# A change to a kernel

A Trainium2 kernel in raw Bass. Each change is traced through the code before it is run; then its result is given, and at the end why.

## The inputs

From the reference program:

~~~python
kernel_name = 'mk_audio_tower_d1_tok_audfeat1024_r4_93ba7c'
~~~

The reference program's inputs, by name, type and shape:

~~~text
x: float32 [32, 375, 256]
L0_tok_conv_w: float32 [256, 256, 2]
L0_tok_conv_b: float32 [256]
L0_tok_ln_gamma: float32 [256]
L0_tok_ln_beta: float32 [256]
L0_attn_W_q: float32 [256, 256]
L0_attn_W_k: float32 [256, 256]
L0_attn_W_v: float32 [256, 256]
L0_attn_W_o: float32 [256, 256]
L0_attn_W_down_kv: float32 [256, 64]
L0_attn_W_up_k: float32 [64, 256]
L0_attn_W_up_v: float32 [64, 256]
L0_ffn_gate_w: float32 [16, 256]
L0_ffn_Wg: float32 [16, 1024, 256]
L0_ffn_Wu: float32 [16, 1024, 256]
L0_ffn_Wd: float32 [16, 256, 1024]
L0_ffn_Sg: float32 [512, 256]
L0_ffn_Su: float32 [512, 256]
L0_ffn_Sd: float32 [256, 512]
~~~

## The kernel

This version passes the check below. Parts that the changes do not touch are left out, as marked.

~~~python
import numpy as np
import concourse.bass as bass
from concourse import mybir
from contextlib import ExitStack
F32, F16, I32 = mybir.dt.float32, mybir.dt.float16, mybir.dt.int32
ALU = mybir.AluOpType
ACT = mybir.ActivationFunctionType
AX = mybir.AxisListType
B, S, D = 32, 188, 256
HT = S // 2
TILES = 2 * B
T = B * S
NH, HD = 16, 16
E, CAP = 16, 2 * T // 16
FF, SF = 4 * D, 2 * D
DL = 64
ROW = D + E
WSCALE = 64.0
# ... lines 19 to 21 left out
CG = 4
CH = T // 8
NJ = CH // HT
SLOT_A, SLOT_B = 24, 32
SLOT_TILES = 6
# ... lines 27 to 37 left out
QE = 4
QC = QE * 64
HP = NH // 2
NS = 12
LEAD = 18
KR = 3 * HD
CW = 3 * 128
HS = CW // 2
TAIL = S - 128
MW = HP + 64
C_ID, C_ONES, C_LOW, C_DECAY = 0, 128, 256, 384
# ... lines 49 to 59 left out
class Chain:
    def __init__(self, eng, sem):
        self.eng, self.sem, self.base, self.n = eng, sem, 0, 0
# ... lines 63 to 68 left out
    def wait(self):
        self.eng.wait_ge(self.sem, self.base + self.n)
    def enter(self, i, per):
        self.start, self.per, self.n = self.base + self.n, per, 0
# ... lines 73 to 76 left out
def build(nc, x_t, conv_w, conv_b, gamma, beta, wq, wk_t, wv_t, wo, w_down, w_up_k, w_up_v, gate, s_g, s_u, s_d,
# ... lines 78 to 80 left out
    q_dram, k_dram = (nc.dram_tensor(f"{n}_halves", (B, 2, 2, 128, S), F16) for n in ("q", "k"))
    o_dram = nc.dram_tensor("weighed", (4, 128, S), F32)
    r_dram = nc.dram_tensor("inverse_sums", (NH, S), F32)
    ctx = ExitStack()
    with ctx:
# ... lines 86 to 90 left out
        bank = [PSUM[:, 512 * i:512 * (i + 1)] for i in range(8)]
        C = sb("constants", [128, C_ALL])
        ident = C[:, C_ID:C_ID + 128]
        H = sb("hidden", [128, TILES, D])
# ... lines 95 to 125 left out
        at2 = Place()
        QD, KD = ([at2(HP * CW, F16) for _ in range(2)] for _ in range(2))
        assert at2.at <= W_ALL
        at2.at = W_ALL
# ... lines 130 to 132 left out
        XTH, XTL = ([at2(2 * S, F16) for _ in range(2)] for _ in range(2))
        XF, QF, KF, VF = at2(2 * S), at2(2 * S), at2(2 * S), at2(2 * D)
        QS, KS2 = at2(4 * S, F16), at2(4 * S, F16)
        QX, KX = ([at2(HP * S, F16) for _ in range(2)] for _ in range(2))
        MAX = [at2(2 * HP + MW) for _ in range(2)]
        SC = [at2(S) for _ in range(4)]
        PT = at2(NS * S)
        OS = [at2(4 * S) for _ in range(2)]
        OD, RD, ON = at2(2 * S), at2(2 * S), at2(2 * S)
        SUMS, RS = at2(47), at2(47)
        OTH, OTL = at2(2 * S, F16), at2(2 * S, F16)
        AGGR2 = at2(4)
# ... lines 145 to 151 stand in the diff
        XR = [at3(2 * D) for _ in range(RING)]
        SCT = [Place(prep + (2 + j) * 2 * D)(CHUNK) for j in range(2)]
        PSC = at3(TILES * E)
        LT = [at3(CHUNK), Place(prep + 2 * D)(CHUNK)]
        LMAX, LSUM, LINV = ([at3(E) for _ in range(2)] for _ in range(3))
        SD2 = at3(TILES)
        XR += [Place(at3.at + i * 2 * D)(2 * D) for i in range(2)]
        A16, B16 = (Place(at3.at + i * CH)(8 * 128, F16) for i in range(2))
# ... lines 160 to 174 left out
        IDX = sb("slot_tokens", [128, E, SLOT_TILES], I32)
# ... lines 176 to 180 left out
        XG = [Place(4136)(SLOT_TILES * ROW), at6(SLOT_TILES * ROW)]
# ... lines 182 to 185 left out
        at6.at = 4136 + SLOT_TILES * ROW
# ... lines 187 to 193 left out
        def meet(eng):
            eng.drain().then_inc(engines_met, 1)
            met[id(eng)] = met.get(id(eng), 0) + 5
            eng.wait_ge(engines_met, met[id(eng)])
# ... lines 198 to 209 left out
        s_done, scaled, st_done, multiplied, shifted, exp_done, weighed = (
            sem(n) for n in ("scores_done", "max_done", "turned_scores_done", "multiplied", "max_taken", "exp_done", "weighed"))
        mt_done, mth_ready, mt_ready = sem("max_turned"), sem("max_hi_ready"), sem("max_lo_ready")
        xn_ready, xt_done, xf_ready, xtl_ready = (sem(n) for n in ("xn_ready", "xt_done", "xf_ready", "xtl_ready"))
        xth_ready, qh_ready, kh_ready = sem("xth_ready"), sem("qh_ready"), sem("kh_ready")
        q_done, qf_ready, ql_ready, k_done, kf_ready, kl_ready = (
            sem(n) for n in ("q_done", "qf_ready", "ql_ready", "k_done", "kf_ready", "kl_ready"))
        v_done, vf_ready, v_ready = sem("v_done"), sem("vf_ready"), sem("v_ready")
        os_ready, sums_inverse, on_ready, oth_ready, otl_ready, y_done, y_added, dve2 = (
            sem(n) for n in ("os_ready", "sums_inverse", "on_ready", "oth_ready", "otl_ready", "y_done", "y_added", "dve2"))
        q_out, k_out, o_out, od_in, sums_in, rs_out, rd_in = (
            sem(n) for n in ("q_out", "k_out", "o_out", "od_in", "sums_in", "rs_out", "rd_in"))
        s_in, st_in = [sem("s_in0"), sem("s_in1")], [sem("st_in0"), sem("st_in1")]
# ... lines 223 to 229 stand in the diff
            if not isinstance(count, int) or count > 0:
                eng.wait_ge(sem_, count)
        def ahead(b, par, j, lag):
            return b + (j + lag) // NS, (par + (j + lag) // NS) % 2, (j + lag) % NS
        def tiles_of(i):
            return [(u, (2 * i + u) // 3, (2 * i + u) % 3) for u in range(2)]
# ... lines 236 to 247 stand in the diff
            body(1, 1, 1)
            with eng.Fori(1, B // 4 - 1) as i:
                body(2 * i, 0, 2)
                body(2 * i + 1, 1, 2)
            body(B // 2 - 2, 0, 3)
            body(B // 2 - 1, 1, 3)
# ... lines 254 to 297 left out
        def rows_ready(eng, b):
            pooled = on_pool(b)
            eng.wait_ge(row_ready[pooled], sum(on_pool(a) == pooled for a in range(b + 1)))
        def normal_rows(eng, tensor_scalar, b):
            if b >= XRING:
                eng.wait_ge(rt_done, b - XRING + 1)
                eng.wait_ge(row_out[b % XRING], 32 * (b // XRING))
# ... lines 305 to 311 left out
        def turned_batches(s, late):
            first = 4 * s + 2 + 2 * late
            return range(first, min(first + 2, B))
        def in_two(eng, dst, src, landed):
            for rows in (slice(0, 80), slice(80, HT)):
                eng.dma_start(dst[rows], src[rows]).then_inc(landed, 16)
        def row_slots_out(eng, slots_):
            for i in slots_:
                eng.wait_ge(row_out[i], 32 * len(range(i, B, XRING)))
        passed = sem("waits_passed")
        def hold(eng):
            eng.sem_inc(passed, 1)
        @block.sync
        def _(sp):
            sp.dma_start(C[:, :], const).then_inc(const_in, 16)
            for dst, src in ((WKT, wk_t), (WVT, wv_t), (WDN, w_down)):
                sp.dma_start(dst.rearrange("p (c n) -> p c n", c=2), src.rearrange("(c p) n -> p c n", p=128)).then_inc(fold_in, 16)
            sp.dma_start(WUK[0:DL, :], w_up_k).then_inc(fold_in, 16)
            sp.dma_start(WUV[0:DL, :], w_up_v).then_inc(fold_in, 16)
            sp.dma_start(WS[:, W_CONV:W_Q].rearrange("p (c n) -> p c n", c=4), conv_w.rearrange("(c p) n -> p c n", p=128)).then_inc(conv_w_in, 16)
            for dst, src in ((BIAS, conv_b), (GAM, gamma), (BET, beta)):
                sp.dma_start(dst, src.rearrange("(a n) -> a n", a=1).broadcast_to((128, D))).then_inc(bias_in, 16)
            for j in range(RING):
                sp.dma_start(XS[j], x_t[j, :, :]).then_inc(x_in[j], 16)
            for o, src, c in ((W_Q, wq, 2), (W_O, wo, 2)):
                sp.dma_start(WS[:, o:o + 512].rearrange("p (c n) -> p c n", c=c), src.rearrange("(c p) n -> p c n", p=128)).then_inc(weights_in, 16)
            sp.dma_start(WS[:, W_GATE:W_SG].rearrange("p (c n) -> p c n", c=2), gate.rearrange("(c p) n -> p c n", p=128)).then_inc(weights_in, 16)
            for o, src, c in ((W_SG, s_g, 2), (W_SU, s_u, 2), (W_SD, s_d, 4)):
                sp.dma_start(WS[:, o:o + 1024].rearrange("p (c n) -> p c n", c=c), src.rearrange("(c p) n -> p c n", p=128)).then_inc(weights_in, 16)
# ... lines 341 to 349 left out
            for par in range(2):
                sp.dma_start(MT[par], blank[:, 0:HS]).then_inc(blanks_in, 16)
            for i in range(4, B // RING):
                load_x(i)
                for par in range(2):
                    v = (*QD, *KD, *V)[2 * (i - 4) + par] if i < 7 else None
# ... lines 356 to 372 stand in the diff
                    hold(sp)
                    sp.dma_start(dram[c, :, :, :, :].rearrange("l c p n -> p (l c) n"), halves.rearrange("p (m n) -> p m n", m=4)).then_inc(landed, 16)
            def spread_halves(b, par):
                c = b + 2
                if valid(c):
                    if isinstance(c, int) and c < 2:
                        sp.wait_ge(blanks_in, 16 * 9)
                    sp.wait_ge(q_out, 16 * c + 16)
# ... lines 381 to 401 stand in the diff
                    hold(sp)
                    at_least(sp, on_ready, c)
                    hold(sp)
                    heads = r_dram[:, :].rearrange("(j g) n -> g j n", g=4)
                    for g in range(4):
                        sp.dma_start(RD[64 * (g % 2):64 * (g % 2) + 64, g // 2 * S:(g // 2 + 1) * S],
                                     heads[g].unsqueeze(1).broadcast_to((4, HD, S))).then_inc(rd_in, 16)
                write(k_dram, b + 3, KS2, kl_ready, k_out)
# ... lines 410 to 448 left out
            def load(e, i):
                src = (e_g, e_u, e_d)[i]
                sp.dma_start(WST[:, i * 2048:(i + 1) * 2048], src[e, :, :]).then_inc(w_in[i], 16)
# ... lines 452 to 464 left out
        def _(pool):
            nc.gpsimd.memset(BROW, 0.0).then_inc(rows_set, 1)
            nc.gpsimd.memset(ONE16, 1.0).then_inc(rows_set, 1)
            def add_beta(g, par):
                pool.wait_ge(scale_done, CG * g + CG)
                tiles_ = bass.ts(g, CG) if not isinstance(g, int) else slice(CG * g, CG * g + CG)
                nc.gpsimd.tensor_tensor(H[0:HT, tiles_, :], LN[par][0:HT, :].rearrange("p (t n) -> p t n", t=CG),
                                        BET[0:HT, :].unsqueeze(1).broadcast_to((HT, CG, D)), ALU.add).then_inc(bet_done, 1)
# ... lines 473 to 484 left out
            def low(dst, src, hi, src_ready, c, ready):
                if valid(c):
                    pool.wait_ge(src_ready, c + 1)
                    nc.gpsimd.tensor_tensor(dst, src, hi, ALU.subtract).then_inc(ready, 1)
            def heads_out(c, par):
                if valid(c):
                    pool.wait_ge(os_ready, 4 * c + 4)
                    hold(pool)
                    nc.gpsimd.dma_start(SUMS[0:64, :], OS[par][HD:128:32, :].rearrange("j (g q n) -> j g q n", g=4, q=4)).then_inc(sums_in, 16)
                    nc.gpsimd.dma_start(o_dram[:, :, :].rearrange("g p n -> p g n"), OS[par].rearrange("p (g n) -> p g n", g=4)).then_inc(o_out, 16)
            def dense_heads(c):
                if valid(c):
                    pool.wait_ge(o_out, 16 * c + 16)
                    at_least(pool, on_ready, c)
                    hold(pool)
                    heads = o_dram[:, :, :].rearrange("g (j r) n -> (g j) r n", r=32)
                    for i in range(2):
                        nc.gpsimd.dma_start(OD[:, i * S:(i + 1) * S], heads[8 * i:8 * i + 8, 0:HD, :]).then_inc(od_in, 16)
            def divide(c):
                if valid(c):
                    pool.wait_ge(od_in, 32 * c + 32)
                    pool.wait_ge(rd_in, 64 * c + 64)
                    at_least(pool, otl_ready, c)
                    nc.gpsimd.tensor_tensor(ON, OD, RD, ALU.mult).then_inc(on_ready, 1)
                    pool.wait_ge(on_ready, c + 1)
                    at_least(pool, y_done, c)
# ... lines 511 to 523 stand in the diff
                pool.wait_ge(ready_in, count)
                nc.gpsimd.tensor_tensor(dst, f, hi, ALU.subtract).then_inc(ready, 1)
            pool.wait_ge(rstd2_done, 1)
            for b in range(XRING):
                if on_pool(b):
                    normal_rows(pool, nc.gpsimd.tensor_scalar, b)
            for s in range(STEPS):
# ... lines 531 to 535 left out
                if s == FIRST:
                    pool.wait_ge(rt_done, B)
# ... lines 538 to 552 left out
            def gather(par, m):
                n = slot_rows(m)
                nc.gpsimd.indirect_dma_start(
                    XG[par][0:n, m * ROW:(m + 1) * ROW], None, xtab[:, :],
                    bass.IndirectOffsetOnAxis(ap=IDXG[par][0:n, m:m + 1], axis=0)).then_inc(xg_in[par], 16)
# ... lines 558 to 611 left out
        def _(act):
            def copy(dst, src, scale=1.0):
                return nc.scalar.activation(dst, src, ACT.Copy, scale=scale)
            act.wait_ge(m1_done, 1)
            copy(M1[0:DL, :], bank[0][0:DL, 0:256]).then_inc(m1_copied, 1)
            for i in range(2):
                act.wait_ge(fold_done, i + 1)
                copy(WS[:, W_K + 512 * i:W_K + 512 * (i + 1)], bank[2 + i][:, :]).then_inc(fold_copied, 1)
            act.wait_ge(half_added, 4)
            copy(WH[:, W_CONV:W_Q], WS[:, W_CONV:W_Q], WSCALE).then_inc(hi_done, 1)
# ... lines 622 to 624 left out
            copy(BHI[32:33, :], BIAS[32:33, :], WSCALE).then_inc(hi_done, 1)
            def high_input(b, j):
# ... lines 627 to 629 left out
                copy(XH[j], XS[j]).then_inc(xh_ready, 1)
            def conv_group(g, par, age):
# ... lines 632 to 640 left out
                if age == 0:
                    act.wait_ge(weights_in, 16 * 6)
                    copy(WH[:, W_Q:W_GATE], WS[:, W_Q:W_GATE], WSCALE).then_inc(hi_done, 1)
                if age == 1:
                    copy(WH[:, W_GATE:], WS[:, W_GATE:], WSCALE).then_inc(hi_done, 1)
# ... lines 646 to 652 left out
            def exponential(b, par, n):
                c, cpar, i = ahead(b, par, n, -1)
                if valid(c):
                    act.wait_ge(shifted, NS * c + i + 1)
                    at_least(act, weighed, 4 * c + i // 3 - 1)
                    nc.scalar.activation(PT[:, i % 6 * 2 * S:(i % 6 + 1) * 2 * S], TB[i % 3], ACT.Exp).then_inc(exp_done, 1)
            def evacuate(full, from_, c, done, ready):
                if valid(c):
                    act.wait_ge(done, c + 1)
                    copy(full, from_[:, 0:2 * S]).then_inc(ready, 1)
            def high(hi, full, c, in_place, ready, stored=None):
                if valid(c):
                    act.wait_ge(in_place, c + 1)
                    if stored is not None:
                        at_least(act, stored, 16 * c)
                    copy(hi, full).then_inc(ready, 1)
            def x_norm(c):
# ... lines 670 to 672 left out
                    act.wait_ge(xt_done, c)
                hold(act)
                for qt in range(2):
                    t = 2 * c + qt
# ... lines 677 to 704 stand in the diff
                    for h2 in range(2):
                        copy(MT[par][32 * h2:32 * h2 + HP, :], XB[0:HP, h2 * HS:(h2 + 1) * HS], -1.0 / 16).then_inc(mth_ready, 1)
            def keep_heads(c, cpar, g):
                if valid(c):
                    act.wait_ge(weighed, 4 * c + g + 1)
                    if g == 0:
                        at_least(act, o_out, 16 * c - 16)
                        at_least(act, sums_in, 16 * c - 16)
                    copy(OS[cpar][:, g * S:(g + 1) * S], OB).then_inc(os_ready, 1)
# ... lines 714 to 744 stand in the diff
            def values_of_slots(q, n):
                act.wait_ge(hot_a, q + 1)
                ao = AO[q % 2][0:HT, :].rearrange("p (a j w) -> p a j w", a=SLOT_A, j=NJ)
                for j in range(2 * n, 2 * n + 2):
                    last = copy(ao[:, :, j], ao[:, :, j], C[0:HT, C_VAL + j:C_VAL + j + 1])
                last.then_inc(hot_row, 1)
            def high_rows(b):
                act.wait_ge(rt_done, b + 1)
                k, at = tokens(b)
                copy(TOKH[:, k, :, at], turned_rows(b)).then_inc(rth_ready, 1)
            high_rows(0)
            high_rows(1)
            for s in range(STEPS):
# ... lines 758 to 763 left out
                nc.scalar.activation(SGEL[s % 2], bank[2 * (s % 2)][:, 0:CHUNK], ACT.Gelu, scale=1.0 / WSCALE).then_inc(gel_ready, 1)
                if s in exp_steps:
                    for q in exp_steps[s]:
                        act.wait_ge(lsub_done, q + 1)
                        v = PSC[0:HT, q * 16 * E:(q + 1) * 16 * E]
                        nc.scalar.activation(v, v, ACT.Exp, scale=1.0 / WSCALE).then_inc(lexp_done, 1)
# ... lines 770 to 772 left out
                copy(SHH[k % 2][:, m * CHUNK:(m + 1) * CHUNK], SHF[m]).then_inc(hh_ready, 1)
                for b in turned_batches(s, 1):
                    high_rows(b)
                for q in quads_at(s, 0):
# ... lines 777 to 781 left out
                    copy(LT[q // 3], bank[quad_bank[q]][:, 0:CHUNK]).then_inc(lt_ready, 1)
                if s in (LOGITS + 2, LOGITS + 3):
# ... lines 784 to 786 left out
                    copy(SCT[i], bank[6 + i][:, 0:4 * HT]).then_inc(sct_ready, 1)
# ... lines 788 to 792 left out
            def high_weights(e, i, h, par):
                act.wait_ge(w_in[i], 16 * e + 16)
                c = slice((4 * i + h) * 512, (4 * i + h + 1) * 512)
                copy(WEH[par][:, c], WST[:, c], WSCALE).then_inc(wh_ready[i], 1)
            def high_tokens(e):
                for i in range(4):
                    act.wait_ge(xgt_done, 4 * e + i + 1)
                    c, t0, n = i % 2, 512 * (i // 2), (512, CAP - 512)[i // 2]
                    copy(XGH[:, c * CAP + t0:c * CAP + t0 + n], bank[6 + c][:, 0:n]).then_inc(xgh_ready, 1)
            def expert(e, par, first, last):
                for s in range(17):
                    if s < 16:
                        act.wait_ge(egu_done, 16 * e + s + 1)
                        act.wait_ge(ehf_ready, 16 * e + s + 1)
                        nc.scalar.activation(EGEL[s % 2], bank[2 * (s % 2)][:, 0:CHUNK], ACT.Gelu, scale=1.0 / WSCALE).then_inc(egel_ready, 1)
                    if s > 0:
                        n, m = (s - 1) // 8, (s - 1) % 8
                        act.wait_ge(ehf_ready, 16 * e + s + 2)
                        copy(HEH[:, m * CAP + n * CHUNK:m * CAP + (n + 1) * CHUNK], EHF[(s - 1) % RING]).then_inc(ehh_ready, 1)
# ... lines 812 to 822 left out
        def _(dve):
# ... lines 824 to 832 left out
            def low_weights(c0, c1, count):
                dve.wait_ge(hi_done, count)
                nc.vector.scalar_tensor_tensor(WL[:, c0:c1], WS[:, c0:c1], WSCALE, WH[:, c0:c1], ALU.mult, ALU.subtract).then_inc(lo_done, 1)
            low_weights(W_CONV, W_Q, 1)
            dve.wait_ge(hi_done, 2)
            nc.vector.scalar_tensor_tensor(BROW[32:33, :], BIAS[32:33, :], WSCALE, BHI[32:33, :], ALU.mult, ALU.subtract).then_inc(lo_done, 1)
# ... lines 839 to 898 left out
            for par in range(2):
                nc.vector.memset(MAX[par][:, 3 * HP:2 * HP + MW], 0.0).then_inc(cleared, 1)
            def low_max(c, par):
                if valid(c):
                    dve.wait_ge(mth_ready, 2 * c + 2)
                    for h2 in range(2):
                        p = 32 * h2
                        last = nc.vector.scalar_tensor_tensor(
                            MT[par][64 + p:64 + p + HP, :], XB[0:HP, h2 * HS:(h2 + 1) * HS], -1.0 / 16,
                            MT[par][p:p + HP, :], ALU.mult, ALU.subtract)
                    last.then_inc(mt_ready, 1)
# ... lines 910 to 914 left out
            def add_out(c):
                if valid(c):
                    dve.wait_ge(y_done, c + 1)
                    hold(dve)
                    both = H[0:HT, bass.ts(c, 2), :].rearrange("p t n -> p (t n)")
                    nc.vector.scalar_tensor_tensor(both, WB[0:HT, :], 1.0 / WSCALE, both, ALU.mult, ALU.add).then_inc(y_added, 1)
            def row_stats(c, qt):
                if valid(c):
                    dve.wait_ge(y_added, c + 1)
                    hold(dve)
                    nc.vector.bn_stats(STAT2[qt][0:HT, :], H[0:HT, 2 * c + qt, :]).then_inc(dve2, 1)
            def row_moments(c):
                if valid(c):
                    dve.wait_ge(dve2, 5 * c + 2)
                    hold(dve)
                    for qt in range(2):
                        nc.vector.bn_aggr(AGGR2[0:HT, 2 * qt:2 * qt + 2], STAT2[qt][0:HT, :]).then_inc(dve2, 1)
            def keep_moments(c):
                if valid(c):
                    dve.wait_ge(dve2, 5 * c + 4)
                    hold(dve)
                    nc.vector.tensor_copy(MV[0:HT, bass.ts(c, 2), :], hsplit(AGGR2[0:HT, :])).then_inc(dve2, 1)
            def row_max(b, par, n):
                c, cpar, i = ahead(b, par, n, LEAD - 1)
                if valid(c):
                    dve.wait_ge(s_done, NS * c + i + 1)
                    at_least(dve, scaled, NS * c + i - 1)
                    hold(dve)
                    for u, a, t in tiles_of(i):
                        last = nc.vector.tensor_tensor_reduce(
                            out=SC[i % 2 * 2 + u], in0=SB[i % 2][:, u * S:(u + 1) * S], in1=C[:, C_DECAY + t * S:C_DECAY + (t + 1) * S], scale=1.0,
                            scalar=-3e38, op0=ALU.mult, op1=ALU.max, accum_out=MAX[cpar][:, t * HP + a:t * HP + a + 1])
                    last.then_inc(scaled, 1)
            def times_decay(b, i):
                if valid(b):
                    dve.wait_ge(st_done, NS * b + i + 1)
                    at = C_DECAY + 2 * i % 3 * S
# ... lines 952 to 971 stand in the diff
            nc.vector.reciprocal(RSTD[0:HT, :, 0], SD2[0:HT, :]).then_inc(rstd2_done, 1)
            dve.wait_ge(rstd2_done, 1)
            def low_rows(b):
                dve.wait_ge(rth_ready, b + 1)
                k, at = tokens(b)
                nc.vector.tensor_tensor(TOKL[:, k, :, at], turned_rows(b), TOKH[:, k, :, at], ALU.subtract).then_inc(rtl_ready, 1)
            def logits_less_max(q):
# ... lines 979 to 984 left out
                nc.vector.tensor_tensor(exps, logits, most.unsqueeze(3).broadcast_to((HT, 4, 4, E)), ALU.subtract).then_inc(lsub_done, 1)
            def scores_of(q):
# ... lines 987 to 992 left out
                nc.vector.tensor_tensor(exps, exps, LINV[q % 2][0:HT, :].unsqueeze(2).broadcast_to((HT, 16, E)), ALU.mult).then_inc(score_ready, 1)
# ... lines 994 to 1028 left out
            def tokens_of_slots(half):
# ... lines 1030 to 1037 left out
                both = I32T.rearrange("p (q a) -> p q a", q=4)[:, 2 * half:2 * half + 2]
                step.link(nc.vector.tensor_reduce(both, offset.rearrange("p q c a -> p q a c"), AX.X, ALU.add))
            def list_half(half, experts_):
                for ei in experts_:
                    src = I32T[32 * ei:32 * ei + SLOT_B, :].rearrange("p (q m i) -> p q m i", m=SLOT_TILES, i=4)[:, 2 * half:2 * half + 2]
                    for i in range(4):
                        dst = IDX[32 * i:32 * i + 32, 8 * half:8 * half + 8, :].rearrange("p (q k) m -> p q k m", k=QE)[:, :, ei]
                        nc.vector.tensor_copy(dst, src[:, :, :, i]).then_inc(idx_listed, 1)
# ... lines 1046 to 1145 left out
            def low_tokens(e, par, steps):
# ... lines 1147 to 1153 left out
                rows = XG[par].rearrange("p (m n) -> p m n", n=ROW)[:, :, bass.ds(D + e, 1)]
                nc.vector.tensor_scalar(WT[par].unsqueeze(2), rows, 1.0 / (WSCALE * HSCALE), None, ALU.mult).then_inc(wt_ready, 1)
# ... lines 1156 to 1184 left out
        def _(pe):
            mm = nc.tensor.matmul
# ... lines 1187 to 1197 left out
            with pe.Fori(0, B // 4) as i:
                for par in range(2):
                    for j in range(2):
                        pe.wait_ge(xl_ready, 4 * i + 2 * par + j + 1)
                        xh, xl = XH[2 * par + j], XL[2 * par + j]
                        for qt in range(2):
                            t = 2 * j + qt
                            pe.wait_ge(gam_done, 2 * CG * i + CG * par + t + 1)
                            to = bank[CG * par + t][0:HT, 0:D]
                            mm(to, ONE16, BROW, start=True, stop=False)
                            n = 0
                            for c in range(4):
                                w = slice(W_CONV + c * D, W_CONV + (c + 1) * D)
                                x = slice(c * S + qt * HT, c * S + (qt + 1) * HT)
                                for a, w_ in split3(xh[:, x], xl[:, x], WH[:, w], WL[:, w]):
                                    last = mm(to, a, w_, start=False, stop=n == 11)
                                    n += 1
                            last.then_inc(conv_done, 1)
            meet(pe)
            def scores(b, par, n):
# ... lines 1218 to 1224 stand in the diff
                                  start=True, stop=True)
                    last.then_inc(s_done, 1)
            def take_max(b, par, n):
                c, cpar, i = ahead(b, par, n, -1)
                if valid(c):
# ... lines 1230 to 1233 left out
                    pe.wait_ge(multiplied, NS * c + i + 1)
                    for u, a, t in tiles_of(i):
                        last = mm(TB[i % 3][:, u * S:(u + 1) * S], block_tile(SEL, a, t), MT[cpar][:, 0:S],
                                  start=False, stop=True, skip_group_check=True)
                    last.then_inc(shifted, 1)
            def turned_scores(b, par, n):
# ... lines 1240 to 1246 stand in the diff
                                  QX[cpar][0:2 * KR, a * S:(a + 1) * S], start=u == 0, stop=False, skip_group_check=True)
                    last.then_inc(st_done, 1)
            def weigh(c, cpar, g):
                if not valid(c):
                    return
# ... lines 1252 to 1263 stand in the diff
                    n = 0
                    for k in range(2):
                        w = slice(w0 + k * D + g * 128, w0 + k * D + (g + 1) * 128)
                        x = slice(k * S, (k + 1) * S)
                        for w_, a in split3(WH[:, w], WL[:, w], XTH[par][:, x], XTL[par][:, x]):
                            last = mm(WB[:, g * S:(g + 1) * S], w_, a, start=n == 0, stop=n == 5)
# ... lines 1270 to 1285 stand in the diff
                    for k in range(2):
                        w = slice(W_O + k * D, W_O + (k + 1) * D)
                        x = slice(k * S + qt * HT, k * S + (qt + 1) * HT)
                        for a, w_ in split3(OTH[:, x], OTL[:, x], WH[:, w], WL[:, w]):
                            last = mm(WB[0:HT, qt * D:(qt + 1) * D], a, w_, start=n == 0, stop=n == 5)
                            n += 1
                last.then_inc(y_done, 1)
            def turn_x(c):
                for k in range(2):
                    for qt in range(2):
                        x = qt * D + k * 128
                        last = nc.tensor.transpose(XB[:, k * S + qt * HT:k * S + (qt + 1) * HT], XN[0:HT, x:x + 128], ident[0:HT, 0:HT])
                last.then_inc(xt_done, 1)
            def turn_max(c, par):
                for t in range(3):
                    last = nc.tensor.transpose(XB[0:MW, t * 128:(t + 1) * 128], MAX[par][:, t * HP:t * HP + MW], ident)
# ... lines 1302 to 1311 stand in the diff
                    project(b + 3, 1 - par, W_Q, q_done)
# ... lines 1313 to 1340 stand in the diff
                    if valid(b + 1):
                        pe.wait_ge(mt_ready, b + 2)
                    elif valid(b + 3):
                        pe.wait_ge(xf_ready, b + 4)
                    turn_x(b + 4)
            def batch(b, par):
                for n in range(NS):
# ... lines 1348 to 1394 left out
            def turned_logits(q):
                pe.wait_ge(rtl_ready, 8 * q + 8 if q < 2 else B)
# ... lines 1397 to 1410 left out
            def turn_scores(i):
                pe.wait_ge(score_ready, 2 * i + 2)
                pe.wait_ge(lsub_done, i + 3)
                for h in range(4):
                    at = (4 * i + h) * 8 * E
                    last = nc.tensor.transpose(bank[6 + i][:, h * HT:(h + 1) * HT], PSC[0:HT, at:at + 8 * E], ident[0:HT, 0:HT])
                last.then_inc(sct_done, 1)
            def hot_quarter(q):
# ... lines 1419 to 1421 left out
                for c in range(8):
                    to = slice(q % 2 * 8 * SLOT_A + c * SLOT_A, q % 2 * 8 * SLOT_A + (c + 1) * SLOT_A)
# ... lines 1424 to 1432 left out
            for s in range(STEPS):
# ... lines 1434 to 1449 left out
                if FIRST < s <= done:
                    pe.wait_ge(count_ready, s - FIRST)
                    mm(bank[7][:, 0:1], C[:, C_ONES:C_ONES + 128], COUNT, start=True, stop=True).then_inc(total_done, 1)
                if s == done + 2:
                    pe.wait_ge(slots, 2)
                    mm(bank[6][:, 0:1], C[:, C_ONES:C_ONES + 128], CGT, start=True, stop=True)
                    mm(bank[6][:, 1:2], C[:, C_LOW:C_LOW + 128], CEQ, start=True, stop=True).then_inc(gt_total, 1)
                if s == done + 5:
                    pe.wait_ge(slots, 9)
                    mm(bank[7][:, 0:1], C[:, C_LOW:C_LOW + 128], LASTC, start=True, stop=True).then_inc(offs_done, 1)
# ... lines 1460 to 1482 left out
            def expert(e, par, first, last_):
# ... lines 1484 to 1504 left out
                for m in range(SLOT_TILES):
                    rows = slot_rows(m)
# ... lines 1507 to 1524 left out
def constants():
# ... lines 1526 to 1531 left out
    for t in range(4):
        at = (t % 3 * 128 + p) % HS
        decay = np.exp(-0.01 * np.abs(at[:, None] - pos[None])) / 16 / WSCALE ** 2
        c[:, C_DECAY + t * S:C_DECAY + (t + 1) * S] = np.where(at[:, None] < S, decay, 0.0)
    c[:, C_VAL:C_VAL + 8] = p[:, None] + 1 + HT * np.arange(NJ)[None]
    c[:, C_BASE:C_BASE + 8] = CH * np.arange(8)[None] - 1
    c[:, C_BIT:C_BIT + 32] = 2.0 ** np.maximum(29 - np.arange(32), 0)
    c[:, C_EPS] = EPS
    c[:, C_EPS64] = EPS * WSCALE ** 2
    return c
def score_tables():
# ... lines 1543 to 1553 stand in the diff
    import concourse.bacc as bacc
    from concourse.bass_utils import run_bass_kernel_spmd
    a = np.asarray
    xp = np.pad(a(x), ((0, 0), (0, 1), (0, 0))).reshape(B, S, 4, 128).transpose(0, 3, 2, 1).reshape(B, 128, 4 * S)
# ... lines 1558 to 1567 stand in the diff
    }
    nc = bacc.Bacc("TRN2", target_bir_lowering=False, num_devices=1)
    data = {k: np.ascontiguousarray(a(v)) for k, v in data.items()}
    args = {k: nc.dram_tensor(k, v.shape, mybir.dt.from_np(v.dtype), kind="ExternalInput").ap() for k, v in data.items()}
    out = nc.dram_tensor("out", (T, D), F32, kind="ExternalOutput").ap()
    build(nc, **args, out=out)
    r = run_bass_kernel_spmd(nc, [data], core_ids=[0])
    return r.results[0]["out"].reshape(B, S, D)
~~~

## The check

Each version is built for the chip and then run in the instruction-level simulator with its race detector on. The run must end, and the outputs must be finite and agree with the reference within bounds. A version can fail by a data race, a semaphore race, a deadlock, NaN or inf, wrong values, a read of memory that it has not written, or a refusal by the build. The simulator fills memory that was never written with NaN and refuses most reads of bytes that still belong to an earlier tile. The race detector takes semaphore waits and drains, with what follows from them, as order. Queue order serves between TensorE's matmuls and transposes, except in the row-tile case below; on another engine it does not order a compute instruction's write after an earlier compute instruction's read, whatever the distance. It also counts as data races, when nothing orders them, two engines on one PSUM bank and 32-partition quadrant, reads included; two matmuls from different row tiles of one tiling mode into one bank and quadrant; and two Pool instructions in which different Q7 cores both read or both write the same 16 partitions, the cores being counted from each operand's start partition. A wait on an engine's compute instruction covers its earlier compute instructions. Most reads of SBUF or PSUM bytes last written under another tensor's name are refused, padding included.

## Change 1, to the kernel above

~~~diff
--- before.py
+++ after.py
@@ -145,7 +145,7 @@
         STAT2 = [at2(6) for _ in range(2)]
         at2.at = max(at2.at, at0.at)
         MT = [at2(HS, F16) for _ in range(2)]
-        V = [at2(3 * HP * 64) for _ in range(2)]
+        V = [at2(3 * HP * 32) for _ in range(2)]
         at3 = Place()
         TOKH, TOKL = (at3(2 * T, F16).rearrange("p (k c n) -> p k c n", k=KS, c=2) for _ in range(2))
         prep = at3.at
@@ -223,7 +223,7 @@
         blanks_in, cleared = sem("blanks_in"), sem("pads_cleared")
         SB = [bank[i][:, 0:2 * S] for i in range(2)]
         TB = [bank[2 + i][:, 0:2 * S] for i in range(3)]
-        OB, XB, WB = bank[5][:, 0:S], bank[6], bank[7]
+        OB, VB, XB, WB = bank[5][:, 0:S], bank[5][:, D:2 * D], bank[6], bank[7]
         def valid(b):
             return not isinstance(b, int) or 0 <= b < B
         def at_least(eng, sem_, count):
@@ -236,12 +236,12 @@
         def block_tile(blocks, a, t):
             return blocks[:, a * CW + t * 128:a * CW + (t + 1) * 128]
         def batches(eng, body):
-            for b in range(-4, 2):
+            for b in range(-4, 4):
                 body(b, b % 2)
-            with nc.Fori(1, B // 2 - 2, engines=bass.OrderedEngineSet([eng.engine]), head_slot={eng.engine: 0}) as i:
+            with nc.Fori(2, B // 2 - 2, engines=bass.OrderedEngineSet([eng.engine]), head_slot={eng.engine: 0}) as i:
                 body(2 * i, 0)
                 body(2 * i + 1, 1)
-            for b in range(B - 4, B + 2):
+            for b in range(B - 4, B + 3):
                 body(b, b % 2)
         def conv_groups(eng, body):
             body(0, 0, 0)
@@ -356,17 +356,18 @@
                     if v is not None:
                         sp.dma_start(v, value_rows if i == 6 else blank).then_inc(blanks_in, 16)
             meet(sp)
-            def rows(dram, c, h2, low):
-                return dram[c, low, :, :, :].rearrange("c (a h d) n -> h d (c a) n", h=2, d=HD)[h2]
-            def read(blocks, dense, dram, c, lows, par, landed):
-                for h2 in range(2):
-                    for r in range(3):
-                        p = h2 * KR + r * HD
-                        if blocks is not None:
-                            dst = blocks[par][p:p + HD, :].rearrange("p (a n) -> p a n", n=CW)[:, :, h2 * HS:h2 * HS + S]
-                        else:
-                            dst = dense[par][p:p + HD, :].rearrange("p (a n) -> p a n", n=S)
-                        sp.dma_start(dst, rows(dram, c, h2, lows[r])).then_inc(landed[par], 16)
+            def read(blocks, dense, dram, c, single, par, landed):
+                both = 1 - single // 2
+                if blocks is None:
+                    for low, r, n in ((1, single, 1), (0, both, 2)):
+                        src = dram[c, low, :, :, :].rearrange("h (d a) n -> (h d) (a n)", a=HP)
+                        sp.dma_start(dense[par][32 * r:32 * (r + n), :], src.unsqueeze(0).broadcast_to((n, 32, HP * S)) if n > 1 else src).then_inc(landed[par], 16)
+                else:
+                    for h2 in range(2):
+                        for r in range(3):
+                            p = 32 * r + HD * h2
+                            sp.dma_start(blocks[par][p:p + HD, :].rearrange("p (a n) -> p a n", n=CW)[:, :, h2 * HS:h2 * HS + S],
+                                         dram[c, int(r == single), h2, :, :].rearrange("(d a) n -> d a n", a=HP)).then_inc(landed[par], 16)
             def write(dram, c, halves, low_ready, landed):
                 if valid(c):
                     sp.wait_ge(low_ready, c + 1)
@@ -381,21 +382,20 @@
                     hold(sp)
                     at_least(sp, s_done, NS * (c - 1))
                     hold(sp)
-                    read(QD, None, q_dram, c, (0, 1, 0), par, s_in)
+                    read(QD, None, q_dram, c, 0, par, s_in)
                     sp.wait_ge(k_out, 16 * c + 16)
                     hold(sp)
-                    read(None, KX, k_dram, c, (0, 0, 1), par, s_in)
+                    read(None, KX, k_dram, c, 2, par, s_in)
                 if valid(b + 1):
                     at_least(sp, st_done, NS * b)
                     hold(sp)
-                    read(None, QX, q_dram, b + 1, (0, 1, 0), 1 - par, st_in)
+                    read(None, QX, q_dram, b + 1, 0, 1 - par, st_in)
+                    read(KD, None, k_dram, b + 1, 2, 1 - par, st_in)
                 c = b - 1
                 if valid(c):
                     sp.wait_ge(sums_inverse, c + 1)
                     hold(sp)
                     sp.dma_start(r_dram[:, :].rearrange("h (q n) -> (h q) n", q=4), RS[0:64, :]).then_inc(rs_out, 16)
-                if valid(b + 1):
-                    read(KD, None, k_dram, b + 1, (0, 0, 1), 1 - par, st_in)
                 write(q_dram, b + 3, QS, ql_ready, q_out)
                 if valid(c):
                     sp.wait_ge(rs_out, 16 * c + 16)
@@ -511,13 +511,13 @@
                     hold(pool)
                     nc.gpsimd.tensor_copy(OTH, ON).then_inc(oth_ready, 1)
             def batch(b, par):
+                low(XTL[1 - par], XF, XTH[1 - par], xth_ready, b + 3, xtl_ready)
+                heads_out(b - 1, 1 - par)
+                divide(b - 2)
                 low(OTL, ON, OTH, oth_ready, b - 2, otl_ready)
-                heads_out(b - 1, 1 - par)
-                low(XTL[1 - par], XF, XTH[1 - par], xth_ready, b + 3, xtl_ready)
+                low(QS[:, 2 * S:4 * S], QF, QS[:, 0:2 * S], qh_ready, b + 3, ql_ready)
                 dense_heads(b - 1)
-                low(QS[:, 2 * S:4 * S], QF, QS[:, 0:2 * S], qh_ready, b + 3, ql_ready)
                 low(KS2[:, 2 * S:4 * S], KF, KS2[:, 0:2 * S], kh_ready, b + 3, kl_ready)
-                divide(b - 1)
             batches(pool, batch)
             meet(pool)
             def low_hidden(dst, f, hi, ready_in, count, ready):
@@ -677,28 +677,26 @@
                     last = nc.scalar.activation(XN[0:HT, qt * D:(qt + 1) * D], H[0:HT, t, :], ACT.Identity,
                                                 bias=MSCALED[0:HT, t, :], scale=RSTD[0:HT, t, :])
                 last.then_inc(xn_ready, 1)
-            def evacuate_values(c):
-                if valid(c):
-                    act.wait_ge(v_done, c + 1)
-                    copy(VF[:, 0:D], WB[:, 0:D], 1.0 / WSCALE)
-                    copy(VF[0:TAIL, D:2 * D], WB[0:TAIL, D:2 * D], 1.0 / WSCALE).then_inc(vf_ready, 1)
+            def evacuate_values(c, t):
+                if valid(c):
+                    act.wait_ge(v_done, 2 * c + t + 1)
+                    if t == 0:
+                        at_least(act, v_ready, 5 * c)
+                        copy(VF[:, 0:D], VB, 1.0 / WSCALE).then_inc(vf_ready, 1)
+                    else:
+                        copy(VF[0:TAIL, D:2 * D], WB[0:TAIL, D:2 * D], 1.0 / WSCALE).then_inc(vf_ready, 1)
             def values(c, par, h2):
                 if not valid(c):
                     return
                 if h2 == 0:
-                    act.wait_ge(vf_ready, c + 1)
+                    act.wait_ge(vf_ready, 2 * c + 2)
                     if isinstance(c, int) and c < 2:
                         act.wait_ge(blanks_in, 16 * 9)
                     at_least(act, weighed, 4 * c - 4)
-                to = V[par].rearrange("p (t a h w) -> p t a h w", t=3, a=HP, h=2)[:, :, :, h2, 0:HD]
-                first, second = (VF[:, w * D:(w + 1) * D].rearrange("p (a h d) -> p a h d", h=2, d=HD)[:, :, h2, :] for w in range(2))
-                if h2 == 0:
-                    copy(to[:, 0], first).then_inc(v_ready, 1)
-                    copy(to[0:TAIL, 1], second[0:TAIL]).then_inc(v_ready, 1)
-                else:
-                    copy(to[64:128, 1], first[0:64]).then_inc(v_ready, 1)
-                    copy(to[0:64, 2], first[64:128]).then_inc(v_ready, 1)
-                    copy(to[64:64 + TAIL, 2], second[0:TAIL]).then_inc(v_ready, 1)
+                for t, p0, n, q0, at in (((0, 0, 128, 0, 0), (1, 0, TAIL, 0, D)), ((1, 64, 64, 0, 0), (2, 0, 64, 64, 0), (2, 64, TAIL, 0, D)))[h2]:
+                    src = VF[q0:q0 + n, at:at + D].rearrange("p (a h d) -> p a h d", h=2, d=HD)[:, :, h2, :]
+                    dst = V[par][p0:p0 + n, :].rearrange("p (t a w) -> p t a w", t=3, w=32)[:, t, :, 0:HD]
+                    copy(dst, src).then_inc(v_ready, 1)
             def high_max(c, par):
                 if valid(c):
                     act.wait_ge(mt_done, c + 1)
@@ -714,31 +712,36 @@
             def batch(b, par):
                 for n in range(NS):
                     exponential(b, par, n)
-                    if n == 1:
-                        keep_heads(b - 1, 1 - par, 3)
-                    elif n % 3 == 1:
-                        keep_heads(b, par, (n - 4) // 3)
                     if n == 0:
                         evacuate(XF, XB, b + 3, xt_done, xf_ready)
                     elif n == 1:
                         if valid(b + 3) and valid(b + 1):
-                            act.wait_ge(v_done, b + 2)
+                            act.wait_ge(v_done, 2 * b + 4)
                         high(XTH[1 - par], XF, b + 3, xf_ready, xth_ready)
-                        evacuate_values(b + 1)
-                    elif n in (2, 3):
-                        values(b + 1, 1 - par, n - 2)
+                        keep_heads(b - 1, 1 - par, 3)
+                    elif n == 2:
+                        evacuate_values(b + 1, 1)
+                        values(b + 1, 1 - par, 0)
+                    elif n == 3:
+                        values(b + 1, 1 - par, 1)
                     elif n == 4:
                         evacuate(QF, WB, b + 3, q_done, qf_ready)
+                        keep_heads(b, par, 0)
                     elif n == 5:
                         high(QS[:, 0:2 * S], QF, b + 3, qf_ready, qh_ready, q_out)
                     elif n == 6:
                         evacuate(KF, WB, b + 3, k_done, kf_ready)
                     elif n == 7:
                         high(KS2[:, 0:2 * S], KF, b + 3, kf_ready, kh_ready, k_out)
+                        keep_heads(b, par, 1)
                     elif n == 8:
+                        high_max(b + 1, 1 - par)
+                    elif n == 9:
                         x_norm(b + 4)
                     elif n == 10:
-                        high_max(b + 1, 1 - par)
+                        keep_heads(b, par, 2)
+                    elif n == 11:
+                        evacuate_values(b + 2, 0)
             batches(act, batch)
             meet(act)
             nc.scalar.activation(SD2[0:HT, :], MV[0:HT, :, 1], ACT.Sqrt, bias=C[0:HT, C_EPS:C_EPS + 1]).then_inc(rstd2_in, 1)
@@ -952,20 +955,21 @@
                     nc.vector.tensor_tensor(TB[i % 3], TB[i % 3], C[:, at:at + 2 * S], ALU.mult).then_inc(multiplied, 1)
             def batch(b, par):
                 for n in range(NS):
-                    if n == 11:
-                        row_moments(b - 2)
+                    if n == 0:
+                        row_moments(b - 3)
                     row_max(b, par, n)
                     times_decay(b, n)
-                    if n == 5:
+                    if n == 0:
+                        keep_moments(b - 3)
+                    elif n == 5:
                         invert(b - 1)
                     elif n == 9:
+                        low_max(b + 1, 1 - par)
+                    elif n == 10:
                         add_out(b - 2)
-                    elif n == 10:
+                    elif n == 11:
                         row_stats(b - 2, 0)
                         row_stats(b - 2, 1)
-                    elif n == 11:
-                        keep_moments(b - 2)
-                        low_max(b + 1, 1 - par)
             batches(dve, batch)
             meet(dve)
             dve.wait_ge(rstd2_in, 1)
@@ -1218,7 +1222,7 @@
                 c, cpar, i = ahead(b, par, n, LEAD)
                 if valid(c):
                     if i == 0:
-                        pe.wait_ge(s_in[cpar], 96 * c + 192 - 96 * cpar)
+                        pe.wait_ge(s_in[cpar], 64 * c + 128 - 64 * cpar)
                     at_least(pe, scaled, NS * c + i - 1)
                     for u, a, t in tiles_of(i):
                         last = mm(SB[i % 2][:, u * S:(u + 1) * S], block_tile(QD[cpar][0:2 * KR, :], a, t), KX[cpar][0:2 * KR, a * S:(a + 1) * S],
@@ -1240,7 +1244,7 @@
                 c, cpar, i = ahead(b, par, n, 1)
                 if valid(c):
                     if i == 0:
-                        pe.wait_ge(st_in[cpar], 96 * c + 192 - 96 * cpar)
+                        pe.wait_ge(st_in[cpar], 64 * c + 128 - 64 * cpar)
                     at_least(pe, exp_done, NS * c + i - 2)
                     for u, a, t in tiles_of(i):
                         last = mm(TB[i % 3][:, u * S:(u + 1) * S], block_tile(KD[cpar][0:2 * KR, :], a, t),
@@ -1252,12 +1256,16 @@
                 if g == 0:
                     pe.wait_ge(v_ready, 5 * c + 5)
                 at_least(pe, os_ready, 4 * c + g)
+                if g == 3 and valid(c + 2):
+                    pe.wait_ge(vf_ready, 2 * c + 5)
                 pe.wait_ge(exp_done, NS * c + 3 * g + 3)
-                for t in range(3):
-                    for u in range(2):
-                        v = (t * HP + 2 * g + u) * 64
-                        p = (6 * g + 3 * u + t) % NS * S
-                        last = mm(OB[64 * u:64 * u + 64, :], V[cpar][:, v:v + 64], PT[:, p:p + S], start=t == 0, stop=t == 2)
+                for n in range(2):
+                    for k in range(4):
+                        a, h2 = 2 * g + k // 2, k % 2
+                        t, p0, rows = ((0, 0, 128), (2, 0, 128))[h2] if n == 0 else (1, 64 * h2, 64)
+                        v, p = (t * HP + a) * 32, (3 * a + t) % NS * S
+                        last = mm(OB[32 * k:32 * k + 32, :], V[cpar][p0:p0 + rows, v:v + 32], PT[p0:p0 + rows, p:p + S],
+                                  start=n == 0, stop=n == 1)
                 last.then_inc(weighed, 1)
             def project(c, par, w0, done):
                 for g in range(2):
@@ -1270,16 +1278,15 @@
                             n += 1
                 last.then_inc(done, 1)
             def project_values(c, par, t):
-                rows = (128, TAIL)[t]
+                rows, to = ((128, VB), (TAIL, WB[0:TAIL, D:2 * D]))[t]
                 n = 0
                 for k in range(2):
                     w = slice(W_V + k * D, W_V + (k + 1) * D)
                     x = slice(k * S + t * 128, k * S + t * 128 + rows)
                     for a, w_ in split3(XTH[par][:, x], XTL[par][:, x], WH[:, w], WL[:, w]):
-                        last = mm(WB[0:rows, t * D:(t + 1) * D], a, w_, start=n == 0, stop=n == 5)
+                        last = mm(to, a, w_, start=n == 0, stop=n == 5)
                         n += 1
-                if t == 1:
-                    last.then_inc(v_done, 1)
+                last.then_inc(v_done, 1)
             def project_out(c):
                 for qt in range(2):
                     n = 0
@@ -1302,10 +1309,14 @@
                 last.then_inc(mt_done, 1)
             def job(b, par, n):
                 if n == 0 and valid(b + 1):
+                    if valid(b - 3):
+                        pe.wait_ge(y_added, b - 2)
+                    else:
+                        pe.wait_ge(kf_ready, b + 3 if valid(b + 2) else B)
                     project_values(b + 1, 1 - par, 1)
                 if n == 3 and valid(b + 3):
                     if valid(b + 1):
-                        pe.wait_ge(vf_ready, b + 2)
+                        pe.wait_ge(vf_ready, 2 * b + 4)
                     else:
                         at_least(pe, kf_ready, b + 3)
                     pe.wait_ge(xtl_ready, b + 4)
@@ -1313,28 +1324,28 @@
                 if n == 5 and valid(b + 3):
                     pe.wait_ge(qf_ready, b + 4)
                     project(b + 3, 1 - par, W_K, k_done)
-                if n == 8 and valid(b - 2):
-                    if valid(b + 3):
-                        pe.wait_ge(kf_ready, b + 4)
-                    elif valid(b + 1):
-                        pe.wait_ge(vf_ready, b + 2)
-                    else:
-                        pe.wait_ge(y_added, b - 2)
-                    pe.wait_ge(otl_ready, b - 1)
-                    project_out(b - 2)
-                if n == 9 and valid(b + 1):
+                if n == 7 and valid(b + 1):
                     if isinstance(b, int) and b + 1 == 0:
                         pe.wait_ge(cleared, 2)
                     if valid(b + 3):
                         pe.wait_ge(xf_ready, b + 4)
                     pe.wait_ge(scaled, NS * b + 2 * NS)
                     turn_max(b + 1, 1 - par)
-                if n == 11 and valid(b + 2):
+                if n == 8 and valid(b - 2):
+                    if valid(b + 3):
+                        pe.wait_ge(kf_ready, b + 4)
+                    elif valid(b + 1):
+                        pe.wait_ge(vf_ready, 2 * b + 4)
+                    else:
+                        at_least(pe, y_added, b - 2)
+                    pe.wait_ge(otl_ready, b - 1)
+                    project_out(b - 2)
+                if n == 9 and valid(b + 2):
                     pe.wait_ge(xtl_ready, b + 3)
-                    if valid(b - 2):
-                        pe.wait_ge(y_added, b - 1)
-                    else:
-                        pe.wait_ge(kf_ready, b + 4)
+                    if valid(b + 1):
+                        pe.wait_ge(vf_ready, 2 * b + 4)
+                    if valid(b):
+                        pe.wait_ge(os_ready, 4 * b + 2)
                     project_values(b + 2, par, 0)
                 if n == 11 and valid(b + 4):
                     pe.wait_ge(xn_ready, b + 5)
@@ -1543,11 +1554,10 @@
     p, row = np.arange(128), np.arange(CW)
     inside = row % HS < S
     select = (p[:, None, None] % 32 == np.arange(HP)[None, :, None]) & (p[:, None, None] // 32 % 2 == row // HS) & inside
-    value_rows = np.zeros((128, 3, HP, 2, 32), np.float32)
-    for h2 in range(2):
-        value_rows[:, :, :, h2, HD] = (inside & (row // HS == h2)).reshape(3, 128).T[:, :, None]
+    value_rows = np.zeros((128, 3, HP, 32), np.float32)
+    value_rows[:, :, :, HD] = inside.reshape(3, 128).T[:, :, None]
     return {"select": (16.0 * select).astype(np.float16).reshape(128, HP * CW), "blank": np.zeros((128, HP * CW), np.float16),
-            "value_rows": value_rows.reshape(128, 3 * HP * 64)}
+            "value_rows": value_rows.reshape(128, 3 * HP * 32)}
 def kernel(x, L0_tok_conv_w, L0_tok_conv_b, L0_tok_ln_gamma, L0_tok_ln_beta, L0_attn_W_q, L0_attn_W_k, L0_attn_W_v,
            L0_attn_W_o, L0_attn_W_down_kv, L0_attn_W_up_k, L0_attn_W_up_v, L0_ffn_gate_w, L0_ffn_Wg, L0_ffn_Wu,
            L0_ffn_Wd, L0_ffn_Sg, L0_ffn_Su, L0_ffn_Sd):
@@ -1558,10 +1568,11 @@
     def experts(w, n):
         w = a(w)
         return w.reshape(E, w.shape[1], n, 128).transpose(0, 3, 2, 1).reshape(E, 128, n * w.shape[1])
+    by_pair = np.arange(D).reshape(HP, 2, HD).transpose(1, 2, 0).reshape(D)
     data = {
         "x_t": xp, "conv_w": a(L0_tok_conv_w).transpose(2, 1, 0).reshape(2 * D, D), "conv_b": L0_tok_conv_b,
-        "gamma": L0_tok_ln_gamma, "beta": L0_tok_ln_beta, "wq": a(L0_attn_W_q), "wk_t": a(L0_attn_W_k).T,
-        "wv_t": a(L0_attn_W_v).T, "wo": a(L0_attn_W_o), "w_down": L0_attn_W_down_kv, "w_up_k": a(L0_attn_W_up_k),
+        "gamma": L0_tok_ln_gamma, "beta": L0_tok_ln_beta, "wq": a(L0_attn_W_q)[:, by_pair], "wk_t": a(L0_attn_W_k).T,
+        "wv_t": a(L0_attn_W_v).T, "wo": a(L0_attn_W_o), "w_down": L0_attn_W_down_kv, "w_up_k": a(L0_attn_W_up_k)[:, by_pair],
         "w_up_v": L0_attn_W_up_v, "gate": a(L0_ffn_gate_w).T, "s_g": a(L0_ffn_Sg).T, "s_u": a(L0_ffn_Su).T,
         "s_d": a(L0_ffn_Sd).T, "e_g": experts(L0_ffn_Wg, 2), "e_u": experts(L0_ffn_Wu, 2),
         "e_d": experts(L0_ffn_Wd, 8), "const": constants(), **score_tables(),
~~~

### Trace

1. Hunks, in order.
   - `V` shrinks to 768 floats.
   - `VB` is new, bank 5 columns 256 to 511.
   - `batches` peels -4..3 and 28..34; the loop runs 4..27.
   - `read` uses fewer DMAs and a new row order. SP moves the KD read up.
   - Pool reorders; `divide(b - 2)` replaces `divide(b - 1)`.
   - ACT splits the value evacuation and moves `high_max`, `x_norm` and `keep_heads`.
   - DVE moves `low_max`, `add_out`, stats and moments.
   - PE: DMA counts 64c+128, `weigh` in 32-column tiles, `project_values` split over VB and WB, moved jobs.
   - Host: `value_rows` and `by_pair`.

2. Layout. `by_pair` orders columns (h2, d, a), so chunk h2 row d*8+a holds head 2a+h2. `"(d a) n -> d a n"` reads that. In the dense form h has stride 128·S and d 8·S; 16·8=128, so (h d) merges. Both sides place r, h2, d at partition 32r+16h2+d. V is not permuted, and its copies still use `"p (a h d)"`. Keys take their column order from `w_up_k`, which is permuted; the fold's own lines are left out.

3. Are the three products kept? For Q, `single`=0 gives (low, high, high), the dense form having `both`=1. For K, `single`=2 gives (high, high, low) with `both`=0. The sums are ql·kh, qh·kh, qh·kl, as before. The 64-row destination takes a (2,32,1504) source; the untouched RD load already pairs 64 rows with a (4,HD,S) source.

4. Counts. Each batch has 6 block DMAs and 2 dense ones: 8·16=128. The waits give c=0:128, c=1:128, c=2:256, each the full count for its parity's semaphore. For the KD read, `k_out` for batch b+1 was waited on one SP batch earlier as c=b+2. `st_done >= NS*b` covers turned scores of b-1, the last readers of QX and KD in that parity.

5. `weigh` arithmetic. Rows 0..191 belong to h2=0 and 192..383 to h2=1. Thus h2=0 needs t=0 whole and t=1 rows 0..63; h2=1 needs t=2 whole and t=1 rows 64..127. The code takes exactly these. `p=(3a+t)%12` equals the old 6g+3u+t, and output 32k equals 64u+32h2. `value_rows` gives ones at w=16 on the `inside` rows and zeros elsewhere, so rows 60..63 are zero.

6. Do four open groups harm each other? Each start clears bank 5 in one quadrant only, since M=32, and k names the quadrant. The Trainium skill's PSUM page says groups in different quadrants of a bank are independent. In one quadrant, a 128-row and a 64-row matmul follow each other: different tiling modes, with overlapping rows. The two 64-row tiles (0 and 64) go to different quadrants. Operand starts are 0 or 64, output starts 0/32/64/96, all legal.

7. Bank 5 now has VB beside OB. `project_values(b+2, par, 0)` at n=9 starts a group clearing the bits, but no `weigh` group is open between calls. Does it collide with `keep_heads` reads? It waits `os_ready >= 4b+2`, so g=0 and g=1 of b have been read. If `weigh(b, 2)` were issued before this job, ACT's g=2 read could overlap; those PE batch lines are left out. Its operand, exp 8, is made at ACT n=9 and kept at n=10, consistent with a later issue.
   VB is read at ACT n=11, after `keep_heads(b, par, 2)` has waited for g=2. `weigh` g=3 waits `vf_ready >= 2b+5`, exactly evacuation (b+2, 0). For b=-1 no g=3 exists: evacuation (1,0) precedes the exponentials on ACT, and `weigh(0,0)` waits `exp_done >= 3`, which covers it.

8. Value counters. t=0 of c is issued in batch c-2, t=1 in c-1, so `v_done` and `vf_ready` go 2c+1, 2c+2. ACT n=1 waits 2b+4, both parts of b+1, before overwriting XTH. Evacuation of (c,0) waits `v_ready >= 5c`, so VF of c-1 has been read; (c,1) follows that wait.

9. Bank 7. At n=0 PE waits `y_added >= b-2`, that is `add_out(b-3)` of batch b-1; for b=-1 it waits `kf_ready >= 2`, batch 1's K. n=3 waits `vf_ready >= 2b+4`; n=5 waits `qf_ready`; n=8 waits K, the values or, at b=31, `y_added >= 29`. Every previous reader is named.

10. Bank 6. `turn_max` at n=7 waits `scaled >= 12b+24`. DVE's row_max lag 17 reaches i=11 of b+1 at n=6, and PE's scores reach it at n=5: no cycle. At b=29, with no `xf_ready` wait, the same wait covers `low_max` of batch 28, earlier on DVE, which itself waited for ACT's readers. `turn_x` waits `mt_ready >= b+2`, from n=9. XF's overwrite in the next batch is safe through `xtl_ready >= b+4` at n=3.

11. Pool and SP. `divide(b-2)` needs `rd_in >= 64(b-1)`, sent by SP in batch b-1, which waits only `on_ready >= b-2` from Pool batch b-1. `y_done >= b-2` comes from PE batch b-1. `dense_heads(b-1)` waits `on_ready >= b-1`, met just above it. PE n=8 needs `otl_ready >= b-1`, which Pool reaches needing ACT no later than n=1. The ring unwinds. The last divide is 31 at b=33, the last `project_out` also b=33.

12. DVE statistics. Batch c+2 n=11 makes two counts, batch c+3 n=0 three. `keep_moments` waits 5c+4, so both aggregations have read STAT2 before the next stats; the next aggregation waits 5c+7, covering the copy out of AGGR2. Batch 34 finishes c=31, which explains the extra peel.

13. The riskiest new access is the VB write beside OB reads; `os_ready >= 4*b + 2` and `vf_ready >= 2*c + 5` close it, subject to the unseen `weigh` placement. No fault follows from the printed lines, so a pass is forecast, a bank 5 race being the chief alternative.

Verdict before the run: it passes the check (chance of passing: 77 in 100).

### Result

The version failed with a data race.

~~~text
RaceCondition: Single-core race (core 0)
WRITE(weighed) without proper synchronization with prior op READ(weighed) that updates od_in to 16, but this WRITE only waited on od_in >= 0. Both are SDMA packets (numbered per (queue, engine) ring, over the whole run, in the order their producers registered them): prior is packets on SWDGE queue 0 (qPoolDynamic) engines 4,5,6,7,8,9,10,11 (#2 on engine 0); current is packets on SWDGE queue 0 (qPoolDynamic) engines 0,1,2,3,4,5,6,7,8,9,10,11,12,13,14,15 (#5 on engine 0): the two DMAs spray these bytes over their engines differently (or the simulator does not know which engine moves which byte o [cut]
Prior Instruction I-987 :  PL DMACopy out=[dt.float32@arena_set+19064:[[25000, 128], [1, 1], [1, 188]]] in=[dt.float32@weighed_set:[[6016, 8], [188, 16], [1, 188]]] queue=qPoolDynamic mode=Copy oob_is_err=True cce_op=AluOpType.bypass single_packet=False ant_dge_precooked=False  update:S[od_in]+=16
Current Instruction I-996 :  PL DMACopy out=[dt.float32@weighed_set:[[188, 128], [24064, 4], [1, 188]]] in=[dt.float32@arena_set+18312:[[25000, 128], [188, 4], [1, 188]]] queue=qPoolDynamic mode=Copy oob_is_err=True cce_op=AluOpType.bypass single_packet=False ant_dge_precooked=False  update:S[o_out]+=16
  F
~~~

## Trying a fix

The current DMA, I-996, is the write of `o_dram` in `heads_out`; the prior one, I-987, is a `dense_heads` read of it that raises `od_in` to 16. The write knows only `od_in >= 0`; the message is cut inside its remark on engines. Pool batch b used to end with `divide(b - 1)`, whose `od_in` wait stood before the next `heads_out`. The change runs `heads_out(b - 1, 1 - par)` before `divide(b - 2)`, so weighed can be rewritten while batch b-2 is still being read. The same slip loosens `r_dram`: `sums_in` of b-1 no longer follows the `rd_in` wait of b-2, yet SP rewrites `r_dram` after `sums_inverse`. The repair must restore both waits before `heads_out`; placing the divide first does so, while a lone `od_in` wait would leave `r_dram` open.

~~~diff
--- before.py
+++ after.py
@@ -513,6 +513,6 @@
             def batch(b, par):
                 low(XTL[1 - par], XF, XTH[1 - par], xth_ready, b + 3, xtl_ready)
+                divide(b - 2)
                 heads_out(b - 1, 1 - par)
-                divide(b - 2)
                 low(OTL, ON, OTH, oth_ready, b - 2, otl_ready)
                 low(QS[:, 2 * S:4 * S], QF, QS[:, 0:2 * S], qh_ready, b + 3, ql_ready)
~~~

`divide(b - 2)` waits for `od_in` and `rd_in` of b-2 before `heads_out(b - 1, 1 - par)` is issued, which orders both DRAM reuses. It needs SP and PE work of batch b-1 only, while `heads_out` needs ACT's batch b, so no cycle appears. No count or space changes. The remaining risk is a second fault that the first hid, such as bank 5 with the unseen place of `weigh`, or bank 7. Chance of passing: 72 in 100.

The patched version passed the check.

The run confirms that `divide(b - 2)` before `heads_out(b - 1, 1 - par)` cures the reported race; it was not run on a chip. The move gives up sending the heads before the `od_in` and `rd_in` waits. "must restore both waits before `heads_out`" is too strong: the `rd_in` wait could stand at SP's write of `r_dram`. The links from `sums_in` to `sums_inverse` rest on left-out lines, and no run tested them alone.

## Why change 1 failed

`o_dram` is a single scratch, and its rewrite must be ordered after the full `od_in` count of its previous read, 32 a batch. Both DMAs are on Pool's queue, and within one ring a later packet's write does come after an earlier packet's read, but the message lists engines 4 to 11 for the read and 0 to 15 for the write, so the queue does not order them. Before the change, `divide(b - 1)` took that wait ahead of the next `heads_out`; `os_ready` says nothing about the loads. The rule comes from the message and the Trainium skill's DMA page: nothing orders DMAs across engines. A chip may thus overwrite unread data; not run.

The trace in hindsight. Step 11 went wrong. It followed `divide(b - 2)` and `dense_heads(b - 1)` only for deadlock ("The ring unwinds") and did not ask who still reads `o_dram` and `r_dram` when the next batch writes them.

Listing the waits that moved with `divide` would have shown the gap. `od_in` is waited on only in `divide` among the printed lines, and `heads_out` has `os_ready` alone. Running Pool batch b=2 of the failing version by hand gives `heads_out(1)`, then `divide(0)` with its `od_in >= 32`: the write is issued before the wait.

The same step saw SP's RD loads feed `rd_in`, yet did not test SP's next `rs_out` write against them. The patched version orders Pool's `rd_in` wait before `heads_out`, and so likely before that write, through the unprinted `invert`. The step's "waits only `on_ready >= b-2`" is also too narrow: before its RD loads that SP batch also waits, among others, for `sums_inverse` and, in `write(q_dram, ...)`, for Pool's `ql_ready`; neither wait closes a cycle.

Step 13 then ranked the bank 5 overlap of `VB` and `OB` as the chief risk. The patched version passes with those lines untouched. Its "No fault follows from the printed lines" was false, since `heads_out`, `dense_heads`, `divide` and Pool's new order are all printed.

To carry over. When a consumer that waits on a DMA semaphore moves to a later batch, check every single-buffered DRAM scratch that its wait also guarded: the next write must still be ordered after the previous read is complete, for example by its own wait on the full count or through a chain of others, unless both DMAs move the same bytes on the same rings.
